# Transposing the softmax weights with VectorE 32×32 blocks and SBUF-to-SBUF DMAs instead of TensorE, with new PSUM pools and pipeline lags

A Trainium2 kernel in Tile, reviewed for correctness before it was run.

## The reference

~~~python
import numpy as np
import jax
import jax.numpy as jnp
def _softmax(x, axis=-1):
    return jax.nn.softmax(x, axis=axis)
def _gelu(x):
    return jax.nn.gelu(x, approximate=True)
def _silu(x):
    return jax.nn.silu(x)
def _sigmoid(x):
    return jax.nn.sigmoid(x)
def _layernorm(x, axis=-1, eps=1e-05):
    m = jnp.mean(x, axis=axis, keepdims=True)
    v = jnp.var(x, axis=axis, keepdims=True)
    return (x - m) / jnp.sqrt(v + eps)
def _scatter_add(tgt, idx, src, axis=0):
    return tgt.at[idx].add(src)
def _segment_sum(src, seg, n):
    return jax.ops.segment_sum(src, seg, n)
kernel_name = 'mk_prb_d1_jaxref_r8_0d6f52'
def setup_inputs(seed: int=0):
    np.random.seed(seed)
    _w = jnp.asarray
    def _L0_attn_setup():
        import jax, jax.numpy as jnp
        import numpy as np
        DIM_IN, DIM_K, DIM_V, N_QUERY = (128, 128, 128, 8)
        def _kaiming_uniform(key, shape):
            fan_in = shape[-2] if len(shape) > 1 else shape[-1]
            gain = 1.0 / np.sqrt(3.0)
            bound = gain * np.sqrt(3.0 / fan_in)
            return jax.random.uniform(key, shape, jnp.float32, -bound, bound)
        key = jax.random.key(seed)
        kx, kq, kk, kv, ko = jax.random.split(key, 5)
        x = jax.random.normal(kx, (4, 256, DIM_IN), dtype=jnp.float32)
        proj_q = _kaiming_uniform(kq, (N_QUERY, DIM_IN, DIM_K))
        proj_k = _kaiming_uniform(kk, (DIM_IN, DIM_K))
        proj_v = _kaiming_uniform(kv, (DIM_IN, DIM_V))
        proj_o = _kaiming_uniform(ko, (N_QUERY, DIM_IN, DIM_V))
        return {'x': x, 'proj_q': proj_q, 'proj_k': proj_k, 'proj_v': proj_v, 'proj_o': proj_o}
    _L0_attn_in = _L0_attn_setup()
    def _L0_ffn_setup():
        import jax, jax.numpy as jnp
        import numpy as np
        A, M, H = (4, 128, 128)
        E, N = (8, 512)
        key = jax.random.key(seed)
        kx, k1, k2 = jax.random.split(key, 3)
        x = jax.random.normal(kx, (A, M, H), dtype=jnp.float32)
        w1 = jax.random.normal(k1, (E, H, N), dtype=jnp.float32) * 0.02
        w2 = jax.random.normal(k2, (E, N, H), dtype=jnp.float32) * 0.02
        return {'x': x, 'w1': w1, 'w2': w2}
    _L0_ffn_in = _L0_ffn_setup()
    _d = {'L0_attn_x': _L0_attn_in['x'], 'L0_attn_proj_q': _L0_attn_in['proj_q'], 'L0_attn_proj_k': _L0_attn_in['proj_k'], 'L0_attn_proj_v': _L0_attn_in['proj_v'], 'L0_attn_proj_o': _L0_attn_in['proj_o'], 'L0_ffn_w1': _L0_ffn_in['w1'], 'L0_ffn_w2': _L0_ffn_in['w2']}
    _x0 = _d['L0_attn_x']
    _d['L0_attn_x'] = jax.random.normal(jax.random.fold_in(jax.random.key(seed), 1), (8, 1024, 128), dtype=_x0.dtype)
    del _x0
    return _d
def reference(L0_attn_x, L0_attn_proj_q, L0_attn_proj_k, L0_attn_proj_v, L0_attn_proj_o, L0_ffn_w1, L0_ffn_w2):
    def _L0_attn_ref(x, proj_q, proj_k, proj_v, proj_o):
        import jax, jax.numpy as jnp
        import numpy as np
        DIM_IN, DIM_K, DIM_V, N_QUERY = (128, 128, 128, 8)
        def _kaiming_uniform(key, shape):
            fan_in = shape[-2] if len(shape) > 1 else shape[-1]
            gain = 1.0 / np.sqrt(3.0)
            bound = gain * np.sqrt(3.0 / fan_in)
            return jax.random.uniform(key, shape, jnp.float32, -bound, bound)
        Q = jnp.einsum('bnd,hdk->bhnk', x, proj_q)
        K = jnp.einsum('bmd,dk->bmk', x, proj_k)
        V = jnp.einsum('bmd,dv->bmv', x, proj_v)
        logits = jnp.einsum('bhnk,bmk->bhnm', Q, K)
        weights = jax.nn.softmax(logits, axis=-1)
        O = jnp.einsum('bhnm,bmv->bhnv', weights, V)
        Y = jnp.einsum('bhnv,hdv->bnd', O, proj_o)
        return Y
    def _L0_ffn_ref(x, w1, w2):
        import jax, jax.numpy as jnp
        import numpy as np
        A, M, H = (4, 128, 128)
        E, N = (8, 512)
        mid = jnp.einsum('amh,ehn->aemn', x, w1)
        out = jnp.einsum('aemn,enh->amh', mid, w2)
        return out
    x = L0_attn_x
    xn = _layernorm(x, axis=-1)
    x = x + _L0_attn_ref(xn, L0_attn_proj_q, L0_attn_proj_k, L0_attn_proj_v, L0_attn_proj_o) + _L0_ffn_ref(xn, L0_ffn_w1, L0_ffn_w2)
    return x
_drawn_inputs = setup_inputs
def setup_inputs(seed=0):
    import zlib
    import numpy as np
    out = dict(_drawn_inputs(seed))
    spreads = {}
    factors = {}
    for name, (base, spread) in spreads.items():
        noise = np.random.default_rng([zlib.crc32(name.encode()), seed]).standard_normal(out[name].shape)
        drawn = base * np.exp(spread * noise) if base else spread * noise
        out[name] = jnp.asarray(drawn.astype(out[name].dtype))
    for name, factor in factors.items():
        out[name] = (out[name] * factor).astype(out[name].dtype)
    return out
~~~

## The kernel before

This version passed the check below.

~~~python
from collections import deque
from contextlib import ExitStack
import concourse.bass as bass
import concourse.tile as tile
from concourse import mybir
from concourse.bass import ts
from concourse.masks import make_identity
from concourse._compat import with_exitstack
F32 = mybir.dt.float32
AF = mybir.ActivationFunctionType
ALU = mybir.AluOpType
AX = mybir.AxisListType
PSUM = bass.MemoryType.PSUM
@with_exitstack
def kernel_body(
    ctx: ExitStack,
    tc: tile.TileContext,
    x: bass.AP,
    proj_q: bass.AP,
    proj_k: bass.AP,
    proj_v: bass.AP,
    proj_o: bass.AP,
    w1: bass.AP,
    w2: bass.AP,
    out: bass.AP,
):
    nc = tc.nc
    P = 128
    EPS = 1e-5
    B, S, D = x.shape
    H = proj_q.shape[0]
    NE, _, NF = w1.shape
    NB = S // P
    GN = 4
    GS = GN * P
    NG = NB // GN
    NFC = NF // P
    assert D == P and S % GS == 0 and NF == GS
    const = ctx.enter_context(tc.tile_pool(name="const", bufs=1))
    batch = ctx.enter_context(tc.tile_pool(name="batch", bufs=2))
    work = ctx.enter_context(tc.tile_pool(name="work", bufs=2))
    small = ctx.enter_context(tc.tile_pool(name="small", bufs=4))
    ps_sc = ctx.enter_context(tc.tile_pool(name="ps_sc", bufs=2, space=PSUM))
    ps_tr = ctx.enter_context(tc.tile_pool(name="ps_tr", bufs=2, space=PSUM))
    ps_o = ctx.enter_context(tc.tile_pool(name="ps_o", bufs=1, space=PSUM))
    ps_m = ctx.enter_context(tc.tile_pool(name="ps_m", bufs=1, space=PSUM))
    xs, xns, xnTs, kTs, vs, accs, qTs = {}, {}, {}, {}, {}, {}, {}
    def load_x(b):
        xs[b] = batch.tile([P, NB, D], F32, tag="x", name=f"x_{b}")
        nc.sync.dma_start(xs[b], x[b].rearrange("(c p) d -> p c d", p=P))
    load_x(0)
    wk = const.tile([P, P], F32, tag="wk", name="wk")
    wv = const.tile([P, P], F32, tag="wv", name="wv")
    wq = const.tile([P, H, P], F32, tag="wq", name="wq")
    wo = const.tile([P, H, P], F32, tag="wo", name="wo")
    w1s = const.tile([P, NE, NF], F32, tag="w1s", name="w1s")
    w2s = const.tile([P, NE, NFC, D], F32, tag="w2s", name="w2s")
    nc.sync.dma_start(wk, proj_k)
    nc.sync.dma_start(wq, proj_q.rearrange("h d k -> d h k"))
    nc.sync.dma_start(wv, proj_v)
    nc.sync.dma_start(wo, proj_o.rearrange("h d v -> d h v"))
    nc.sync.dma_start(w1s, w1.rearrange("e h n -> h e n"))
    nc.sync.dma_start(w2s, w2.rearrange("e (c p) h -> p e c h", p=P))
    ident = const.tile([P, P], F32, tag="ident", name="ident")
    make_identity(nc, ident)
    eps = const.tile([P, 1], F32, tag="eps", name="eps")
    nc.gpsimd.memset(eps, EPS)
    woT = const.tile([P, H, P], F32, tag="woT", name="woT")
    w1T = const.tile([P, NE, NFC, P], F32, tag="w1T", name="w1T")
    wf = const.tile([P, P], F32, tag="wf", name="wf")
    def misc(name):
        return ps_m.tile([P, GN, P], F32, tag="misc", name=name)
    def flat(t):
        return t.rearrange("p c x -> p (c x)")
    def out_weights(g):
        def run():
            pt = misc(f"pwo_{g}")
            for c in range(GN):
                nc.tensor.transpose(pt[:, c, :], wo[:, g * GN + c, :], ident)
            nc.scalar.copy(woT[:, ts(g, GN), :], pt)
        return run
    def ffn_weights_t(e):
        def run():
            pt = misc(f"pw1_{e}")
            for c in range(NFC):
                nc.tensor.transpose(pt[:, c, :], w1s[:, e, ts(c, P)], ident)
            nc.scalar.copy(w1T[:, e], pt)
        return run
    def ffn_weights():
        pw = misc("pwf")
        for i in range(NE * NFC):
            e, c = divmod(i, NFC)
            nc.tensor.matmul(
                pw[:, 0, :],
                lhsT=w1T[:, e, c, :],
                rhs=w2s[:, e, c, :],
                start=(i == 0),
                stop=(i == NE * NFC - 1),
            )
        nc.vector.tensor_copy(wf, pw[:, 0, :])
    def ffn(b, g):
        def run():
            pf = misc(f"pf_{b}_{g}")
            for c in range(GN):
                nc.tensor.matmul(
                    pf[:, c, :],
                    lhsT=xnTs[b][:, ts(g * GN + c, P)],
                    rhs=wf,
                    start=True,
                    stop=True,
                )
            a = accs[b][:, ts(g, GN), :]
            nc.vector.tensor_add(a, pf, a)
        return run
    def layernorm(b):
        def run():
            st = small.tile([P, NB, 6], F32, tag="st", name=f"st_{b}")
            mv = small.tile([P, NB, 2], F32, tag="mv", name=f"mv_{b}")
            sd = small.tile([P, NB], F32, tag="sd", name=f"sd_{b}")
            rstd = small.tile([P, NB], F32, tag="rstd", name=f"rstd_{b}")
            for c in range(NB):
                nc.vector.bn_stats(st[:, c, :], xs[b][:, c, :])
                nc.vector.bn_aggr(mv[:, c, :], st[:, c, :])
            nc.scalar.activation(sd, mv[:, :, 1], AF.Sqrt, bias=eps)
            nc.vector.reciprocal(rstd, sd)
            xns[b] = batch.tile([P, NB, D], F32, tag="xn", name=f"xn_{b}")
            for c in range(NB):
                nc.gpsimd.tensor_scalar(
                    xns[b][:, c, :],
                    xs[b][:, c, :],
                    mv[:, c, 0:1],
                    rstd[:, c : c + 1],
                    ALU.subtract,
                    ALU.mult,
                )
            xnTs[b] = batch.tile([P, S], F32, tag="xnT", name=f"xnT_{b}")
            kTs[b] = batch.tile([P, S], F32, tag="kT", name=f"kT_{b}")
            vs[b] = batch.tile([P, NB, P], F32, tag="v", name=f"v_{b}")
            accs[b] = batch.tile([P, NB, D], F32, tag="acc", name=f"acc_{b}")
        return run
    def xn_t(b, g):
        def run():
            pt = misc(f"pxn_{b}_{g}")
            for c in range(GN):
                nc.tensor.transpose(pt[:, c, :], xns[b][:, g * GN + c, :], ident)
            nc.scalar.copy(xnTs[b][:, ts(g, GS)], flat(pt))
        return run
    def keys(b, g):
        def run():
            pk = misc(f"pk_{b}_{g}")
            nc.tensor.matmul(
                flat(pk), lhsT=wk, rhs=xnTs[b][:, ts(g, GS)], start=True, stop=True
            )
            nc.vector.tensor_copy(kTs[b][:, ts(g, GS)], flat(pk))
        return run
    def values(b, g):
        def run():
            pv = misc(f"pv_{b}_{g}")
            for c in range(GN):
                nc.tensor.matmul(
                    pv[:, c, :],
                    lhsT=xnTs[b][:, ts(g * GN + c, P)],
                    rhs=wv,
                    start=True,
                    stop=True,
                )
            nc.scalar.copy(vs[b][:, ts(g, GN), :], pv)
        return run
    def queries(b, h, g):
        def run():
            if g == 0:
                qTs[b, h] = work.tile([P, S], F32, tag="qT", name=f"qT_{b}_{h}")
            pq = misc(f"pq_{b}_{h}_{g}")
            nc.tensor.matmul(
                flat(pq), lhsT=wq[:, h, :], rhs=xnTs[b][:, ts(g, GS)], start=True, stop=True
            )
            nc.vector.tensor_copy(qTs[b, h][:, ts(g, GS)], flat(pq))
        return run
    def prepare(b):
        return (
            [layernorm(b)]
            + [xn_t(b, g) for g in range(NG)]
            + [keys(b, g) for g in range(NG)]
            + [values(b, g) for g in range(NG)]
        )
    steps = [(b, h, n) for b in range(B) for h in range(H) for n in range(NB)]
    groups = [(b, h, g) for b in range(B) for h in range(H) for g in range(NG)]
    es, sums, eTs, oTs, pos = {}, {}, {}, {}, {}
    def logits(i):
        b, h, n = steps[i]
        k, j = divmod(i, GN)
        if j == 0:
            sums[k] = small.tile([P, GN], F32, tag="sums", name=f"sums_{k}")
        pl = ps_sc.tile([P, S], F32, tag="sc", name=f"pl_{i}")
        for g in range(NG):
            nc.tensor.matmul(
                pl[:, ts(g, GS)],
                lhsT=qTs[b, h][:, ts(n, P)],
                rhs=kTs[b][:, ts(g, GS)],
                start=True,
                stop=True,
            )
        nmax = small.tile([P, 1], F32, tag="nmax", name=f"nmax_{i}")
        nc.vector.reduce_max(nmax, pl, AX.X, negate=True)
        es[i] = work.tile([P, S], F32, tag="e", name=f"e_{i}", bufs=3)
        nc.scalar.activation(
            es[i], pl, AF.Exp, bias=nmax, accum_out=sums[k][:, j : j + 1]
        )
    def weights_t(i):
        k, j = divmod(i, GN)
        if j == 0:
            eTs[k] = work.tile([P, NB, GS], F32, tag="eT", name=f"eT_{k}")
        e = es.pop(i)
        for g in range(NG):
            pt = ps_tr.tile([P, GN, P], F32, tag="tr", name=f"pt_{i}_{g}")
            for c in range(GN):
                nc.tensor.transpose(pt[:, c, :], e[:, ts(g * GN + c, P)], ident)
            dst = eTs[k][:, ts(g, GN), ts(j, P)]
            if g % 2 == 0:
                nc.vector.tensor_copy(dst, pt)
            else:
                nc.scalar.copy(dst, pt)
    def weighted_values(k, part):
        b, h, g = groups[k]
        if part == 0:
            pos[k] = ps_o.tile([P, GS], F32, tag="o", name=f"po_{k}")
        per = NB // GN
        for m in range(part * per, (part + 1) * per):
            nc.tensor.matmul(
                pos[k],
                lhsT=vs[b][:, m, :],
                rhs=eTs[k][:, m, :],
                start=(m == 0),
                stop=(m == NB - 1),
            )
        if part == GN - 1:
            oTs[k] = work.tile([P, GS], F32, tag="oT", name=f"oT_{k}")
            nc.vector.tensor_copy(oTs[k], pos.pop(k))
            del eTs[k]
    def project_out(k):
        b, h, g = groups[k]
        oT = oTs.pop(k)
        py = misc(f"py_{k}")
        for c in range(GN):
            nc.tensor.matmul(
                py[:, c, :], lhsT=oT[:, ts(c, P)], rhs=woT[:, h, :], start=True, stop=True
            )
        rinv = small.tile([P, GN], F32, tag="rinv", name=f"rinv_{k}")
        nc.vector.reciprocal(rinv, sums.pop(k))
        for c in range(GN):
            a = accs[b][:, g * GN + c, :]
            nc.vector.scalar_tensor_tensor(
                a,
                py[:, c, :],
                rinv[:, c : c + 1],
                xs[b][:, g * GN + c, :] if h == 0 else a,
                ALU.mult,
                ALU.add,
            )
        if h == H - 1:
            nc.sync.dma_start(
                out[b].rearrange("(c p) d -> p c d", p=P)[:, ts(g, GN), :],
                accs[b][:, ts(g, GN), :],
            )
    for task in prepare(0) + [queries(0, 0, g) for g in range(NG)]:
        task()
    tasks = deque([out_weights(g) for g in range(H // GN)])
    tasks.extend(ffn_weights_t(e) for e in range(NE))
    tasks.append(ffn_weights)
    for i in range(len(steps) + GN + 2):
        if i < len(steps):
            b, h, n = steps[i]
            if n == 0 and h == H // 4 and b + 1 < B:
                load_x(b + 1)
            if n == 0 and h == H // 2 and b + 1 < B:
                tasks.extend(prepare(b + 1))
            if n == 6 and h == 1:
                tasks.extend(ffn(b, g) for g in range(NG))
            if n == 0 and i + NB < len(steps):
                b2, h2, _ = steps[i + NB]
                tasks.extendleft(queries(b2, h2, g) for g in reversed(range(NG)))
            logits(i)
        k, r = divmod(i - (2 * GN + 1), GN)
        if r == 0 and k >= 0:
            project_out(k)
        elif tasks:
            tasks.popleft()()
        if 0 <= i - 1 < len(steps):
            weights_t(i - 1)
        k, part = divmod(i - (GN + 1), GN)
        if 0 <= k < len(groups):
            weighted_values(k, part)
    assert not tasks and not es and not eTs and not oTs
_INS = [
    "L0_attn_x",
    "L0_attn_proj_q",
    "L0_attn_proj_k",
    "L0_attn_proj_v",
    "L0_attn_proj_o",
    "L0_ffn_w1",
    "L0_ffn_w2",
]
_OUTS = [((8, 1024, 128), "float32")]
def kernel(**inputs):
    import numpy as _np
    import concourse.bacc as _bacc
    import concourse.tile as _tile
    from concourse import mybir as _mybir
    from concourse.bass_utils import run_bass_kernel_spmd as _run
    nc = _bacc.Bacc("TRN2", target_bir_lowering=False, num_devices=1)
    arrays, args = {}, []
    for name in _INS:
        a = _np.ascontiguousarray(inputs[name])
        arrays[f"in_{name}_dram"] = a
        args.append(nc.dram_tensor(f"in_{name}_dram", a.shape, _mybir.dt.from_np(a.dtype), kind="ExternalInput").ap())
    for i, (shape, dtype) in enumerate(_OUTS):
        dt = _mybir.dt.from_np(_np.dtype(dtype))
        args.append(nc.dram_tensor(f"out_{i}_dram", shape, dt, kind="ExternalOutput").ap())
    with _tile.TileContext(nc) as tc:
        kernel_body(tc, *args)
    r = _run(nc, [arrays], core_ids=[0])
    got = tuple(r.results[0][f"out_{i}_dram"] for i in range(len(_OUTS)))
    return got[0]
~~~

## The change

The change takes the transposes of the exponentiated logits off TensorE. VectorE transposes each 128×1024 tile in 32×32 blocks into `turned`, and sixteen SBUF-to-SBUF DMAs per group of four query blocks move the blocks to their final quadrants in `eT`. The freed PSUM banks double-buffer the output and misc pools. The consumers run at a longer lag to hide the DMA latency, and two PSUM evacuations move to ScalarE.

~~~diff
--- before.py
+++ after.py
@@ -34,17 +34,19 @@
     GN = 4
     GS = GN * P
     NG = NB // GN
     NFC = NF // P
+    Q = 32
+    NQ = P // Q
+    NC = NB
     assert D == P and S % GS == 0 and NF == GS
     const = ctx.enter_context(tc.tile_pool(name="const", bufs=1))
     batch = ctx.enter_context(tc.tile_pool(name="batch", bufs=2))
     work = ctx.enter_context(tc.tile_pool(name="work", bufs=2))
     small = ctx.enter_context(tc.tile_pool(name="small", bufs=4))
     ps_sc = ctx.enter_context(tc.tile_pool(name="ps_sc", bufs=2, space=PSUM))
-    ps_tr = ctx.enter_context(tc.tile_pool(name="ps_tr", bufs=2, space=PSUM))
-    ps_o = ctx.enter_context(tc.tile_pool(name="ps_o", bufs=1, space=PSUM))
-    ps_m = ctx.enter_context(tc.tile_pool(name="ps_m", bufs=1, space=PSUM))
+    ps_o = ctx.enter_context(tc.tile_pool(name="ps_o", bufs=2, space=PSUM))
+    ps_m = ctx.enter_context(tc.tile_pool(name="ps_m", bufs=2, space=PSUM))
     xs, xns, xnTs, kTs, vs, accs, qTs = {}, {}, {}, {}, {}, {}, {}
     def load_x(b):
         xs[b] = batch.tile([P, NB, D], F32, tag="x", name=f"x_{b}")
         nc.sync.dma_start(xs[b], x[b].rearrange("(c p) d -> p c d", p=P))
@@ -173,9 +175,9 @@
             pq = misc(f"pq_{b}_{h}_{g}")
             nc.tensor.matmul(
                 flat(pq), lhsT=wq[:, h, :], rhs=xnTs[b][:, ts(g, GS)], start=True, stop=True
             )
-            nc.vector.tensor_copy(qTs[b, h][:, ts(g, GS)], flat(pq))
+            nc.scalar.copy(qTs[b, h][:, ts(g, GS)], flat(pq))
         return run
     def prepare(b):
         return (
             [layernorm(b)]
@@ -184,9 +186,9 @@
             + [values(b, g) for g in range(NG)]
         )
     steps = [(b, h, n) for b in range(B) for h in range(H) for n in range(NB)]
     groups = [(b, h, g) for b in range(B) for h in range(H) for g in range(NG)]
-    es, sums, eTs, oTs, pos = {}, {}, {}, {}, {}
+    es, sums, turned, eTs, oTs, pos = {}, {}, {}, {}, {}, {}
     def logits(i):
         b, h, n = steps[i]
         k, j = divmod(i, GN)
         if j == 0:
@@ -208,19 +210,21 @@
         )
     def weights_t(i):
         k, j = divmod(i, GN)
         if j == 0:
-            eTs[k] = work.tile([P, NB, GS], F32, tag="eT", name=f"eT_{k}")
-        e = es.pop(i)
-        for g in range(NG):
-            pt = ps_tr.tile([P, GN, P], F32, tag="tr", name=f"pt_{i}_{g}")
-            for c in range(GN):
-                nc.tensor.transpose(pt[:, c, :], e[:, ts(g * GN + c, P)], ident)
-            dst = eTs[k][:, ts(g, GN), ts(j, P)]
-            if g % 2 == 0:
-                nc.vector.tensor_copy(dst, pt)
-            else:
-                nc.scalar.copy(dst, pt)
+            turned[k] = work.tile([P, NQ, NC, GN, Q], F32, tag="turned", name=f"turned_{k}")
+        nc.vector.transpose(
+            turned[k].rearrange("p k c t q -> p c k t q")[:, :, :, j, :],
+            es.pop(i).rearrange("p (c k q) -> p c k q", k=NQ, q=Q),
+        )
+        if j == GN - 1:
+            move_blocks(k)
+    def move_blocks(k):
+        src = turned.pop(k)
+        eTs[k] = work.tile([P, NQ, NC, GN, Q], F32, tag="eT", name=f"eT_{k}")
+        for r in range(NQ):
+            for d in range(NQ):
+                nc.sync.dma_start(eTs[k][ts(d, Q), r], src[ts(r, Q), d])
     def weighted_values(k, part):
         b, h, g = groups[k]
         if part == 0:
             pos[k] = ps_o.tile([P, GS], F32, tag="o", name=f"po_{k}")
@@ -228,15 +232,18 @@
         for m in range(part * per, (part + 1) * per):
             nc.tensor.matmul(
                 pos[k],
                 lhsT=vs[b][:, m, :],
-                rhs=eTs[k][:, m, :],
+                rhs=eTs[k][:, :, m],
                 start=(m == 0),
                 stop=(m == NB - 1),
             )
         if part == GN - 1:
             oTs[k] = work.tile([P, GS], F32, tag="oT", name=f"oT_{k}")
-            nc.vector.tensor_copy(oTs[k], pos.pop(k))
+            nc.scalar.copy(
+                oTs[k].rearrange("v (t r q) -> v r t q", t=GN, q=Q),
+                pos.pop(k).rearrange("v (r t q) -> v r t q", r=NQ, q=Q),
+            )
             del eTs[k]
     def project_out(k):
         b, h, g = groups[k]
         oT = oTs.pop(k)
@@ -266,29 +273,30 @@
         task()
     tasks = deque([out_weights(g) for g in range(H // GN)])
     tasks.extend(ffn_weights_t(e) for e in range(NE))
     tasks.append(ffn_weights)
-    for i in range(len(steps) + GN + 2):
+    LAG = 2 * GN
+    for i in range(len(steps) + LAG + 2):
         if i < len(steps):
             b, h, n = steps[i]
             if n == 0 and h == H // 4 and b + 1 < B:
                 load_x(b + 1)
             if n == 0 and h == H // 2 and b + 1 < B:
                 tasks.extend(prepare(b + 1))
-            if n == 6 and h == 1:
+            if n == 0 and h == 3:
                 tasks.extend(ffn(b, g) for g in range(NG))
             if n == 0 and i + NB < len(steps):
                 b2, h2, _ = steps[i + NB]
                 tasks.extendleft(queries(b2, h2, g) for g in reversed(range(NG)))
             logits(i)
-        k, r = divmod(i - (2 * GN + 1), GN)
+        k, r = divmod(i - (LAG + GN), GN)
         if r == 0 and k >= 0:
             project_out(k)
         elif tasks:
             tasks.popleft()()
         if 0 <= i - 1 < len(steps):
             weights_t(i - 1)
-        k, part = divmod(i - (GN + 1), GN)
+        k, part = divmod(i - LAG, GN)
         if 0 <= k < len(groups):
             weighted_values(k, part)
     assert not tasks and not es and not eTs and not oTs
 _INS = [
~~~

## The check

The check is the build for the chip, then a run in the instruction-level simulator with its race detector on. The run must end, and the outputs must be finite and agree with the reference within bounds. The ways it can end:

A. it passes
B. a data race: two accesses to the same memory (SBUF, PSUM or DRAM) that nothing orders, a PSUM bank conflict among them
C. a semaphore race: a wait that different increments can meet, or an increment or clear that is not ordered with a wait and can change what the wait sees
D. deadlock or hang: instructions wait on each other for ever, whether the build finds the cycle, the simulator stops, or the run times out
E. NaN or inf turns up in an output or on the way
F. wrong values: finite, but they differ from the reference by more than the check allows
G. a read of memory that was never written or still holds another tile's data, or an access out of bounds
H. the build refuses the kernel: no space, an operand or instruction that the hardware rules do not allow, or a check of the builder such as low-precision accumulation
I. the chip stops the program with an error

## The review, before the run

**Layout, the riskiest part.** The Trainium skill, "VectorE: DVE Perf Modes", says the VectorE transpose works on independent 32×32 blocks.
- Input order is (c, k, q), and the output view has the same shape [128, 8, 4, 32]. So `turned[32r+a, kk, c, j, b]` holds query 32r+b of block j against key 128c+32kk+a.
- `dma_start(eTs[k][ts(d, Q), r], src[ts(r, Q), d])` gives `eT[32d+a, r, c, t, q]`: key 128c+32d+a, query 128t+32r+q. The partition is now the key within block c, which matches `vs[b][:, m, :]`.
- `eTs[k][:, :, m]` yields 4·4·32 = 512 columns in (r, t, q) order.
- The evacuation reads "(r t q)" and writes "(t r q)", so `oT` is back in query order for `oT[:, ts(c, P)]`. Correct.

**Coverage.** Four transposes (j = 0..3) write all 4096 elements per partition of `turned`. Sixteen (r, d) pairs cover all of `eT`. No unwritten bytes are read.

**DMA form.** Each side is 32 partitions by 1024 contiguous floats. Partitions come from dim 0 alone, so no later dim steps partitions. Descriptor counts are tiny.

**Space.**
- PSUM: `ps_sc` 2×2, `ps_o` 2, `ps_m` 2, which is exactly 8 banks.
- SBUF per partition: const about 63,520, batch 49,152, work 90,112 (of which `turned` and `eT` 32,768 each), small about 1,664. The total is about 204,450 bytes. The Trainium skill, "SBUF — State Buffer", gives about 208 KiB (212,992) usable. It fits with about 8 KiB left.

**Slots and lags.**
- `eT[k]` is written at i=4k+4 and last read at 4k+11. `eT[k+2]` starts at 4k+12. Two buffers suffice.
- `turned[k]` is written from 4k+1 and read by DMA at 4k+4. Its slot is next written at 4k+9.
- `sums[k]` is written from 4k and read by `project_out(k)` at 4k+12. `sums[k+4]` starts at 4k+16. Exactly four are live with bufs=4, which is tight but legal.
- `pos[k]` lives from 4k+8 to 4k+11 in one of two banks. `oT` is read one trip later.
- `qT`: the next head's queries run at about 8m+1 and 8m+2. The slot's old reader ended at `logits(8m-1)`, and the new reader starts at 8m+8.
- Every slot's last reader precedes its reuse in code order, so no slot cycle appears.

**Loop ends.** There are 512 steps and 128 groups. `weighted_values(127, 3)` runs at i=519 and `project_out(127)` at 520. The range ends at 521.

**Task queue.**
- `out_weights` runs at i=2 and 3, before `project_out(0)` at 12.
- In batch 0 the first 13 tasks plus two queries drain by i=15.
- `prepare(b+1)` is queued at h=4 and finishes during h=5, ahead of the next batch's queries at h=7.

**`acc` initialisation.** Head 0 writes `acc` at 64b+12 and 64b+16. `ffn` is now queued at 64b+24, after both. The old point, 64b+14, would have been too early, and the move to `n == 0 and h == 3` closes it. The store follows at 64b+68 or later.

**Ordering.** Tile derives the waits from VectorE to DMA, from DMA to TensorE, and back for slot reuse. No manual semaphore exists. Sixteen DMAs per group load the DMA lanes more than before, but the full-count waits belong to Tile.

**PSUM.** `pos` accumulates alone in its bank, with `start` at m=0. Multi-start tiles such as `py` never accumulate across their column slices. ScalarE reads only after the final matmul.

**Numerics.** The transposes and copies move fp32 unchanged. Max subtraction and the late 1/sum scaling are untouched.

**Least trust.** Two builder questions are not settled by the code:
- whether `nc.vector.transpose` takes fp32 operands with three free dims, one of them strided (128, 1024, 1);
- whether `matmul` accepts a [128, 512] output beside a [128, 4, 4, 32] `rhs`. Element counts agree at 512, and the pattern folds to two free dims.

Neither breaks a stated rule.

Chances: A 0.81, B 0.03, C 0.02, D 0.02, E 0.01, F 0.03, G 0.01, H 0.06, I 0.01.

Forecast: A.

## The result

The version passed the check. It also gave the right result on a Trainium2 chip.

## An earlier try

An earlier version of this change read memory that it had not written, or went out of bounds:

~~~text
RuntimeError: Attempt to read data for sbuf tensor acc_1_928 (id: 152) accessed memory that's uninitialized
~~~

From that version to this one:

~~~diff
--- before.py
+++ after.py
@@ -282,7 +282,7 @@
                 load_x(b + 1)
             if n == 0 and h == H // 2 and b + 1 < B:
                 tasks.extend(prepare(b + 1))
-            if n == 6 and h == 1:
+            if n == 0 and h == 3:
                 tasks.extend(ffn(b, g) for g in range(NG))
             if n == 0 and i + NB < len(steps):
                 b2, h2, _ = steps[i + NB]
~~~

## Which parts matter

Each of these was run through the same check:

- the change without its part at lines 44 to 177 (from `ps_tr = ctx.enter_context(tc.tile_pool(name="ps_tr", bufs=2, space=PSU`) of the kernel before: passed the check

## Why

**The ffn trip, which the earlier try decides.** `ffn` does `nc.vector.tensor_add(a, pf, a)`, so it reads `acc`. The first writer of `acc` is `project_out` at head 0.

- Under `divmod(i - (LAG + GN), GN)` with LAG = 8, `project_out(k)` runs at i = 4k+12. For batch b, head 0's two groups write `acc` at 64b+12 and 64b+16.
- The earlier try still queued `ffn` at `n == 6 and h == 1`, which is 64b+14. In batch 1 the queue is otherwise empty: the two query tasks went at 73 and 74. So `ffn(1, 0)` runs at 78, after `project_out(16)` at 76. `ffn(1, 1)` runs at 79, one trip before `project_out(17)` at 80.
- The tool stopped with "accessed memory that's uninitialized" on `acc_1_928`. Batch 0 escaped because the weight tasks were ahead in the queue, so its two `ffn` tasks ran only at 19 and 21.
- In the kernel before, `divmod(i - (2 * GN + 1), GN)` put the writes at 64b+9 and 64b+13, so 64b+14 was late enough. The longer lag broke that distance.
- With `n == 0 and h == 3` the tasks are queued at 64b+24 and run at 64b+27 and 64b+29, behind two queries. That is after both writes and well before the first store of the batch at 64b+68.

That one line is the whole difference between the failing and the passing version.

**The layout.** VectorE transposes independent 32×32 blocks, so after `nc.vector.transpose` a key index sits on the partition but still in the query's quadrant. `nc.sync.dma_start(eTs[k][ts(d, Q), r], src[ts(r, Q), d])` swaps quadrant r with block d. Partition 32d+a then holds key 128c+32d+a, which matches `vs[b][:, m, :]`. The columns come out in (r, t, q) order, and the evacuation into `"v (t r q) -> v r t q"` restores query order. Dropping that rearrangement, or writing `eTs[k][ts(r, Q), d]`, would give finite wrong values (not run).

**Coverage and order through the DMAs.** Four transposes fill `turned[k]`, and sixteen DMAs fill disjoint parts of `eTs[k]`. All of them precede `weighted_values(k, 0)` in code order. Tile supplies the waits, since both sides are its tiles.

**Slots.** `eT[k]` is last read at 4k+11, and `eT[k+2]` begins at 4k+12. `sums[k]` is read at 4k+12, and `sums[k+4]` begins at 4k+16, so all four buffers are in use. A lag one group longer would ask for a fifth `sums` tile in a trip whose code reads the first only afterwards (outcome not run).

**PSUM.** The new pools take 4 + 2 + 2 = 8 banks. The run without the part at lines 44 to 177 kept the old pools and the VectorE copy of the queries, and it also passed. The second `ps_o` and `ps_m` banks and the ScalarE query copy are therefore not what keeps the result right.

**Not settled.** No run isolates the transposes, the DMA moves or the evacuation order. Their correctness rests on the index count above and on the passing result. No timing is shown, so nothing here says whether the change is faster.

## On a chip

A simulator pass leaves open whether the real VectorE transpose and sixteen independently completing DMAs behave as modelled; the Trainium skill, "DMA: Bandwidth & Descriptors", says that only a DMA's full semaphore count means its data has landed. Here the run on a Trainium2 chip gave the right result, which closes the question of values for that run. Speed on the chip rests on nothing shown.

## The review in hindsight

The forecast was right. The deciding step was to count the trips of `acc`: "Head 0 writes `acc` at 64b+12 and 64b+16. `ffn` is now queued at 64b+24, after both." It also said that "The old point, 64b+14, would have been too early", and the earlier try failed on exactly that, at `acc_1_928`.

The layout count, from `turned[32r+a, kk, c, j, b]` through the DMA to the (r, t, q) columns, agrees with the passing result. The slot counts it gives use real trip numbers and hold on a recount; it gives none for `e`, `misc` or the tiles of the `batch` pool.

The two builder doubts it listed under "Least trust", the strided `nc.vector.transpose` operands and the [128, 4, 4, 32] `rhs` against a [128, 512] output, could not be closed from the text. The build accepted both.

## What to carry to other kernels

When a software pipeline's lag grows, recount every task whose place is fixed by a trip number, above all one that reads and updates a buffer that a lagged stage writes first. Count it for a later batch as well as the first: here a backlog in the queue hid the fault in batch 0, and the reported failure was in batch 1. When a transpose is rebuilt from 32×32 VectorE blocks, write out partition and column as index formulas through every move, up to the step that restores the order.
